# Setup of the decay and gain factors: constant loads, their semaphores, and the order of the small Vector and Scalar instructions

A Trainium2 kernel in raw Bass, reviewed for correctness before it was run.

## The reference

~~~python
import numpy as np
import jax
import jax.numpy as jnp
def _softmax(x, axis=-1):
    return jax.nn.softmax(x, axis=axis)
def _gelu(x):
    return jax.nn.gelu(x, approximate=True)
def _silu(x):
    return jax.nn.silu(x)
def _sigmoid(x):
    return jax.nn.sigmoid(x)
def _layernorm(x, axis=-1, eps=1e-05):
    m = jnp.mean(x, axis=axis, keepdims=True)
    v = jnp.var(x, axis=axis, keepdims=True)
    return (x - m) / jnp.sqrt(v + eps)
def _scatter_add(tgt, idx, src, axis=0):
    return tgt.at[idx].add(src)
def _segment_sum(src, seg, n):
    return jax.ops.segment_sum(src, seg, n)
kernel_name = 'mk_adaln_ffn_d1_seqx_r2_f14d94'
def setup_inputs(seed: int=0):
    np.random.seed(seed)
    _w = jnp.asarray
    def _rec_inputs():
        import jax
        import jax.numpy as jnp
        _rk = jax.random.key(seed)
        x = -0.000125 + 0.9999 * jax.random.normal(jax.random.fold_in(_rk, 1), (4, 1024, 1024), jnp.float32)
        _lenS = 1024 - jax.random.randint(jax.random.fold_in(_rk, 7), (4,), 0, max(1, 1024 // 4) + 1, jnp.int32)
        _lenS2 = 1024 - jax.random.randint(jax.random.fold_in(_rk, 8), (4,), 0, max(1, 1024 // 4) + 1, jnp.int32)
        fside_BxSxS_0 = -1.52775e-05 + 0.999936 * jax.random.normal(jax.random.fold_in(_rk, 11), (4, 1024, 1024), jnp.float32)
        cond_512 = -5.03954e-05 + 1.00559 * jax.random.normal(jax.random.fold_in(_rk, 12), (4, 256), jnp.float32)
        return (x, fside_BxSxS_0, cond_512)
    x, fside_BxSxS_0, cond_512 = _rec_inputs()
    def _L0_cond_setup():
        import jax, jax.numpy as jnp
        from jax import lax
        import numpy as np
        B, T, C, TD = (8, 1024, 1024, 256)
        def _bi_wkv(r, k, v, w, u, time_emb):
            tf = jax.nn.sigmoid(jnp.sum(time_emb, axis=-1))[:, None, None]
            decay = jnp.exp(-jnp.exp(w.astype(jnp.float32)))[None, :] * (0.5 + 0.5 * tf[:, :, 0])
            kf = k.astype(jnp.float32)
            vf = v.astype(jnp.float32)
            ek = jnp.exp(jnp.minimum(kf, 30.0))
            ekv = ek * vf
            def step(carry, x):
                a, b = carry
                ekv_t, ek_t = x
                a = a * decay + ekv_t
                b = b * decay + ek_t
                return ((a, b), (a, b))
            ekv_t = jnp.swapaxes(ekv, 0, 1)
            ek_t = jnp.swapaxes(ek, 0, 1)
            init = (jnp.zeros_like(decay), jnp.zeros_like(decay))
            _, (nf, df) = lax.scan(step, init, (ekv_t, ek_t))
            _, (nb, db) = lax.scan(step, init, (ekv_t, ek_t), reverse=True)
            nf = jnp.swapaxes(nf, 0, 1)
            df = jnp.swapaxes(df, 0, 1)
            nb = jnp.swapaxes(nb, 0, 1)
            db = jnp.swapaxes(db, 0, 1)
            euk = jnp.exp(jnp.minimum(u.astype(jnp.float32)[None, None, :] + kf, 30.0))
            num = nf + nb - ekv + euk * vf
            den = df + db - ek + euk
            base = jax.nn.sigmoid(r.astype(jnp.float32)) * (num / jnp.maximum(den, 1e-08))
            out = base * (0.8 + 0.2 * tf)
            return out.astype(r.dtype)
        key = jax.random.key(seed)
        ks = jax.random.split(key, 6)
        return {'r': jax.random.normal(ks[0], (B, T, C), dtype=jnp.float32), 'k': jax.random.normal(ks[1], (B, T, C), dtype=jnp.float32), 'v': jax.random.normal(ks[2], (B, T, C), dtype=jnp.float32), 'w': jax.random.normal(ks[3], (C,), dtype=jnp.float32), 'u': jax.random.normal(ks[4], (C,), dtype=jnp.float32), 'time_emb': jax.random.normal(ks[5], (B, TD), dtype=jnp.float32)}
    _L0_cond_all = _L0_cond_setup()
    _L0_cond_in = {k: v for k, v in _L0_cond_all.items() if k in ('w', 'u')}
    del _L0_cond_all
    def _L0_ffn_setup():
        import jax, jax.numpy as jnp
        import numpy as np
        D_MODEL = 1024
        D_FF = 4096
        BATCH = 4
        SEQ = 1024
        MAX_EXP = 4
        NUM_BITS = 8
        C_CHUNKS = 2
        SCALE = 0.1
        def _pow2_ternary(key, out_dim, in_dim, max_exp):
            k1, k2 = jax.random.split(key)
            t = jax.random.randint(k1, (out_dim, in_dim), -1, 2).astype(jnp.float32)
            e = jax.random.randint(k2, (out_dim, in_dim), 0, max_exp + 1).astype(jnp.float32)
            return t * jnp.exp2(-e)
        def _lookup_act(h):
            total_bits = NUM_BITS * C_CHUNKS
            qmax = 2 ** (total_bits - 1) - 1
            qmin = -2 ** (total_bits - 1)
            q = jnp.clip(jnp.round(h / SCALE), qmin, qmax)
            return jax.nn.gelu(q * SCALE)
        key = jax.random.key(seed)
        kx, k1, k2 = jax.random.split(key, 3)
        x = jax.random.normal(kx, (BATCH, SEQ, D_MODEL), dtype=jnp.float32)
        W1 = _pow2_ternary(k1, D_FF, D_MODEL, MAX_EXP)
        W2 = _pow2_ternary(k2, D_MODEL, D_FF, MAX_EXP)
        return {'x': x, 'W1': W1, 'W2': W2}
    _L0_ffn_all = _L0_ffn_setup()
    _L0_ffn_in = {k: v for k, v in _L0_ffn_all.items() if k in ('W1', 'W2')}
    del _L0_ffn_all
    return {'x': x, 'fside_BxSxS_0': fside_BxSxS_0, 'cond_512': cond_512, 'L0_cond_w': _L0_cond_in['w'], 'L0_cond_u': _L0_cond_in['u'], 'L0_ffn_W1': _L0_ffn_in['W1'], 'L0_ffn_W2': _L0_ffn_in['W2']}
def reference(x, fside_BxSxS_0, cond_512, L0_cond_w, L0_cond_u, L0_ffn_W1, L0_ffn_W2):
    import jax
    import jax.numpy as jnp
    def _L0_cond_ref(r, k, v, w, u, time_emb):
        import jax, jax.numpy as jnp
        from jax import lax
        import numpy as np
        B, T, C, TD = (8, 1024, 1024, 256)
        def _bi_wkv(r, k, v, w, u, time_emb):
            tf = jax.nn.sigmoid(jnp.sum(time_emb, axis=-1))[:, None, None]
            decay = jnp.exp(-jnp.exp(w.astype(jnp.float32)))[None, :] * (0.5 + 0.5 * tf[:, :, 0])
            kf = k.astype(jnp.float32)
            vf = v.astype(jnp.float32)
            ek = jnp.exp(jnp.minimum(kf, 30.0))
            ekv = ek * vf
            def step(carry, x):
                a, b = carry
                ekv_t, ek_t = x
                a = a * decay + ekv_t
                b = b * decay + ek_t
                return ((a, b), (a, b))
            ekv_t = jnp.swapaxes(ekv, 0, 1)
            ek_t = jnp.swapaxes(ek, 0, 1)
            init = (jnp.zeros_like(decay), jnp.zeros_like(decay))
            _, (nf, df) = lax.scan(step, init, (ekv_t, ek_t))
            _, (nb, db) = lax.scan(step, init, (ekv_t, ek_t), reverse=True)
            nf = jnp.swapaxes(nf, 0, 1)
            df = jnp.swapaxes(df, 0, 1)
            nb = jnp.swapaxes(nb, 0, 1)
            db = jnp.swapaxes(db, 0, 1)
            euk = jnp.exp(jnp.minimum(u.astype(jnp.float32)[None, None, :] + kf, 30.0))
            num = nf + nb - ekv + euk * vf
            den = df + db - ek + euk
            base = jax.nn.sigmoid(r.astype(jnp.float32)) * (num / jnp.maximum(den, 1e-08))
            out = base * (0.8 + 0.2 * tf)
            return out.astype(r.dtype)
        return _bi_wkv(r, k, v, w, u, time_emb)
    def _L0_ffn_ref(x, W1, W2):
        import jax, jax.numpy as jnp
        import numpy as np
        D_MODEL = 1024
        D_FF = 4096
        BATCH = 4
        SEQ = 1024
        MAX_EXP = 4
        NUM_BITS = 8
        C_CHUNKS = 2
        SCALE = 0.1
        def _pow2_ternary(key, out_dim, in_dim, max_exp):
            k1, k2 = jax.random.split(key)
            t = jax.random.randint(k1, (out_dim, in_dim), -1, 2).astype(jnp.float32)
            e = jax.random.randint(k2, (out_dim, in_dim), 0, max_exp + 1).astype(jnp.float32)
            return t * jnp.exp2(-e)
        def _lookup_act(h):
            total_bits = NUM_BITS * C_CHUNKS
            qmax = 2 ** (total_bits - 1) - 1
            qmin = -2 ** (total_bits - 1)
            q = jnp.clip(jnp.round(h / SCALE), qmin, qmax)
            return jax.nn.gelu(q * SCALE)
        h = jnp.einsum('bsd,fd->bsf', x, W1)
        a = _lookup_act(h)
        return jnp.einsum('bsf,df->bsd', a, W2)
    x = x + _L0_ffn_ref(_L0_cond_ref(x, fside_BxSxS_0, fside_BxSxS_0, L0_cond_w, L0_cond_u, cond_512), L0_ffn_W1, L0_ffn_W2)
    return x
_drawn_inputs = setup_inputs
def setup_inputs(seed=0):
    import zlib
    import numpy as np
    out = dict(_drawn_inputs(seed))
    spreads = {}
    factors = {}
    for name, (base, spread) in spreads.items():
        noise = np.random.default_rng([zlib.crc32(name.encode()), seed]).standard_normal(out[name].shape)
        drawn = base * np.exp(spread * noise) if base else spread * noise
        out[name] = jnp.asarray(drawn.astype(out[name].dtype))
    for name, factor in factors.items():
        out[name] = (out[name] * factor).astype(out[name].dtype)
    return out
~~~

## The kernel before

This version passed the check below.

Parts that the change does not touch are left out, as marked.

~~~python
from contextlib import ExitStack
import concourse.bass as bass
from concourse import mybir
P = 128
ALU = mybir.AluOpType
ACT = mybir.ActivationFunctionType
F16 = mybir.dt.float16
F32 = mybir.dt.float32
I16 = mybir.dt.int16
I32 = mybir.dt.int32
AX_X = mybir.AxisListType.X
CLIP = 30.0
EXP_CLIP = 10686474581524.463
DEN_MIN = 1e-8
QSTEP = 0.1
OUT_SCALE = 64.0
ACT_SCALE = 16.0
FREE = 1
V_LIMIT = 1000.0
def adaln_ffn_kernel(nc, x, fside, cond, w, u, w1, w2, out):
    B, HALVES, CT, _, T = x.shape
    TD = cond.shape[1]
    STEPS = w1.shape[0]
    DT = w2.shape[0]
    FT = w2.shape[2]
    FPS = FT // STEPS
    BLOCKS = B * HALVES
    ITER = STEPS // 2
    CHUNK = FPS * CT * P
    PIECE = CHUNK // ITER
    assert DT == STEPS == CT and HALVES == 2 and FPS == 4 and CHUNK == FT * P
    with ExitStack() as ctx:
        def sb(name, shape, dt):
            return ctx.enter_context(nc.sbuf_tensor(name, shape, dt))
        def sem(name):
            return ctx.enter_context(nc.semaphore(name))
        w1_half = nc.dram_tensor("w1_half", [STEPS, P, CHUNK], F16).ap()
        w2_half = nc.dram_tensor("w2_half", [DT, P, CHUNK], F16).ap()
# ... lines 39 to 48 left out
        w2_gen = w_gen.rearrange("p s (f m) -> p s f m", f=FT)
        act_gen = act[:, :, :, :].bitcast(F32).rearrange("p f a t -> p f (a t)")
        mix_gen = mix[:, :, :, :, :].bitcast(F32).rearrange("p s c a t -> p s c (a t)")
        V = sb("V", [P, 2, T], F32)
        R = sb("R", [P, 2, T], F32)
        EK = sb("EK", [P, 2, T + 1], F32)
        EKV = sb("EKV", [P, 2, T + 1], F32)
        BON = sb("BON", [P, 2, T], F32)
        NUM = sb("NUM", [P, 2, T], F32)
        DEN = sb("DEN", [P, 2, T], F32)
        RCP = sb("RCP", [P, 2, T], F32)
        VP = sb("VP", [P, 2, T], F32)
        EKP = sb("EKP", [P, 2, T], F32)
        EKVP = sb("EKVP", [P, 2, T], F32)
        carry = sb("carry", [P, 2, CT], F32)
        q16 = sb("q16", [P, 2, T], I16)
        a32 = sb("a32", [P, 4, T], F32)
        xy = sb("xy", [P, 2, T], F32)
        chk_full = sb("chk_full", [P, PIECE], F32)
        chk_half = sb("chk_half", [P, PIECE], F16)
        w_sb = sb("w_sb", [P, CT], F32)
        u_sb = sb("u_sb", [P, CT], F32)
        cond_sb = sb("cond_sb", [P, B, TD], F32)
        tsum = sb("tsum", [P, B], F32)
        tf = sb("tf", [P, B], F32)
        dfac = sb("dfac", [P, B], F32)
        ogain = sb("ogain", [P, B], F32)
        ogain_gen = sb("ogain_gen", [P, B], F32)
        ogain_neg = sb("ogain_neg", [P, B], F32)
        decay = sb("decay", [P, B, CT], F32)
        bad = sb("bad", [P, BLOCKS * 2 * ITER], F32)
        vsum = sb("vsum", [P, BLOCKS * CT], F32)
        verdict = sb("verdict", [P, 4], F32)
        ones = sb("ones", [P, 1], F32)
        flag = sb("flag", [1, 1], I32)
        h_ps = [[ctx.enter_context(nc.psum_tensor(f"h_ps{k}{j}", [P, T], F32)) for j in range(FPS)] for k in range(2)]
        Y_AT = FPS - 2
        y_ps = h_ps[0][Y_AT:]
        f_ps = h_ps[0][0]
        s_const = sem("s_const")
        s_setup = sem("s_setup")
        s_w1cast0 = [sem(f"s_w1cast0_{k}") for k in range(4)]
        s_w1cast = sem("s_w1cast")
        s_w2cast = sem("s_w2cast")
        s_v = [sem(f"s_v{k}") for k in range(2)]
        s_r = [sem(f"s_r{k}") for k in range(2)]
        s_vp = [sem(f"s_vp{k}") for k in range(2)]
        s_exps = sem("s_exps")
        s_expp = sem("s_expp")
        s_tanh = sem("s_tanh")
        s_ekp = sem("s_ekp")
        s_ekvp = sem("s_ekvp")
        s_denp = sem("s_denp")
        s_nump = sem("s_nump")
        s_ek = sem("s_ek")
        s_ekv = sem("s_ekv")
        s_init = sem("s_init")
        s_vchk = sem("s_vchk")
        s_vsq = sem("s_vsq")
        s_vbon = sem("s_vbon")
        s_nfwd = sem("s_nfwd")
        s_dfwd = sem("s_dfwd")
        s_nbwd = sem("s_nbwd")
        s_dbwd = sem("s_dbwd")
        s_carry = sem("s_carry")
        s_num1 = sem("s_num1")
        s_den1 = sem("s_den1")
        s_num2 = sem("s_num2")
        s_den2 = sem("s_den2")
        s_den3 = sem("s_den3")
        s_ln = sem("s_ln")
        s_rcp0 = sem("s_rcp0")
        s_newton = sem("s_newton")
        s_rcp = sem("s_rcp")
        s_gate = sem("s_gate")
        s_out = sem("s_out")
        s_mixhi = sem("s_mixhi")
        s_mix = sem("s_mix")
        s_w1 = [sem(f"s_w1_{k}") for k in range(2)]
        s_w2 = [sem(f"s_w2_{k}") for k in range(2)]
        s_wgen = [sem(f"s_wgen_{k}") for k in range(2)]
        s_h = sem("s_h")
        s_q = [[sem(f"s_q{k}{j}") for j in range(FPS)] for k in range(2)]
        s_gelu = [sem(f"s_gelu{j}") for j in range(FPS)]
        s_ahi = [sem(f"s_ahi{j}") for j in range(FPS)]
        s_alo = [sem(f"s_alo{j}") for j in range(FPS)]
        s_y = sem("s_y")
        s_x = [sem(f"s_x{k}") for k in range(2)]
        s_res = [sem(f"s_res{k}") for k in range(2)]
        s_store = [sem(f"s_store{k}") for k in range(2)]
        s_chkload = sem("s_chkload")
        s_chk = sem("s_chk")
        s_vote = sem("s_vote")
        s_votes = sem("s_votes")
        s_flag = sem("s_flag")
        def begin_free(eng, sems):
            for x in sems:
                eng.sem_inc(x, FREE)
        block = ctx.enter_context(nc.Block())
        def each_block(eng, do_block, first):
            do_block(first, 0, 0, 0)
            with eng.Fori(0, B - 1) as b:
                do_block(first + 1 + 2 * b, b, b + 1, 1)
                do_block(first + 2 + 2 * b, b + 1, b + 1, 0)
            do_block(first + BLOCKS - 1, B - 1, None, 1)
        @block.sync
        def _(sp):
            begin_free(sp, s_store)
            sp.dma_start(w_sb[:], w).then_inc(s_const, 16)
            sp.dma_start(u_sb[:], u).then_inc(s_const, 16)
            sp.dma_start(cond_sb[:, :, :].rearrange("p b t -> p (b t)"),
                         cond.rearrange("(o b) t -> o (b t)", o=1).to_broadcast([P, B * TD])).then_inc(s_const, 16)
            def load_tile(g, pg, b, late, c):
                if late:
                    sp.wait_ge(s_ekvp, FREE + pg)
                    sp.dma_start(VP[:, 0, :], fside[b, 0, c]).then_inc(s_vp[0], 16)
                sp.wait_ge(s_gate, FREE + g)
                sp.dma_start(R[:, 0, :], x[b, int(late), c]).then_inc(s_r[0], 16)
                sp.dma_start(V[:, 0, :], fside[b, int(late), c]).then_inc(s_v[0], 16)
            def load_first_tile(c):
                k = c % 2
                if c >= 2:
                    sp.wait_ge(s_ekvp, FREE + c - 1)
                sp.dma_start(VP[:, k, :], fside[0, 0, c]).then_inc(s_vp[k], 16)
                if c >= 2:
                    sp.wait_ge(s_gate, FREE + c - 1)
                    sp.wait_ge(s_vsq, c - 1)
                sp.dma_start(V[:, k, :], fside[0, 1, c]).then_inc(s_v[k], 16)
                sp.dma_start(R[:, k, :], x[0, 1, c]).then_inc(s_r[k], 16)
            def load_check(n, phase, i):
                full, half = ((w1_full, w1_half), (w2_full, w2_half))[phase]
                sp.wait_ge(s_chk, FREE + 2 * ITER * n + ITER * phase + i)
                sp.dma_start(chk_full[:, :], full[n].rearrange("p (i m) -> i p m", i=ITER)[i]).then_inc(s_chkload, 16)
                sp.dma_start(chk_half[:, :], half[n].rearrange("p (i m) -> i p m", i=ITER)[i]).then_inc(s_chkload, 16)
            for c in range(CT):
                load_first_tile(c)
                if 1 <= c <= 4:
                    s = c - 1
                    sp.wait_ge(s_w1cast0[s], 16)
                    sp.dma_start(w_ring[:, (s + 2) % 4, :], w1_half[s]).then_inc(s_w1[s % 2], 16)
            def load_first_w2():
                for k in range(2):
                    sp.wait_ge(s_h, FREE + FPS * (k + 1))
                    if k == 0:
                        sp.wait_ge(s_w2cast, 16 * DT)
                        sp.wait_ge(s_w1cast, 16 * (STEPS - 4))
                    sp.dma_start(w_ring[:, 2 + k, :], w2_half[k]).then_inc(s_w2[k], 16)
            def residual(n, b, slot, i, k):
                sp.wait_ge(s_store[k], FREE + 16 * (ITER * n + i))
                sp.dma_start(xy[:, k, :], x[b, 1 - slot, 2 * i + k]).then_inc(s_x[k], 16)
            def store(n, b, slot, i, k):
                sp.wait_ge(s_res[k], FREE + ITER * n + i + 1)
                sp.dma_start(out[b, 1 - slot, 2 * i + k], xy[:, k, :]).then_inc(s_store[k], 16)
            def ffn_block(n, b, next_b, slot):
                first = isinstance(n, int) and n == 0
                for i in range(ITER):
                    if next_b is not None:
                        load_tile(CT * (n + 1) + i, CT * next_b + i, next_b, slot == 1, i)
                    if i == 0:
                        for k in range(2):
                            residual(n, b, slot, 0, k)
                    for k in range(2):
                        s = 2 * i + k
                        if first and i == 0:
                            if k == 0:
                                load_first_w2()
                        elif not (next_b is None and i == ITER - 1):
                            sp.wait_ge(s_h, FREE + FT * n + FPS * (s + 1))
                            sp.dma_start(w_ring[:, k, :], w1_half[(s + 2) % STEPS]).then_inc(s_w1[k], 16)
                        if k == 0:
                            load_check(n, 0, i)
                for i in range(ITER):
                    for k in range(2):
                        d = 2 * i + k
                        if next_b is not None and (i, k) == (0, 0):
                            load_tile(CT * (n + 1) + ITER, CT * next_b + ITER, next_b, slot == 1, ITER)
                        if not (next_b is None and i == ITER - 1):
                            sp.wait_ge(s_y, DT * n + d + 1)
                            sp.dma_start(w_ring[:, 2 + k, :], w2_half[(d + 2) % DT]).then_inc(s_w2[k], 16)
                        if k == 0:
                            load_check(n, 1, i)
                        store(n, b, slot, i, k)
                        if next_b is not None and k == 0 and i + 1 < ITER:
                            c = ITER + i + 1
                            load_tile(CT * (n + 1) + c, CT * next_b + c, next_b, slot == 1, c)
                        if i + 1 < ITER:
                            residual(n, b, slot, i + 1, k)
            each_block(sp, ffn_block, 0)
            for k in range(2):
                sp.wait_ge(s_store[k], FREE + 16 * ITER * BLOCKS)
            def general_block(n, b, next_b, slot):
                for c in range(CT):
                    load_tile(CT * n + c, CT * (B + b) + c, b, slot == 0, c)
                for k in range(2):
                    residual(n, b, slot, 0, k)
                for t in range(STEPS + DT):
                    k = t % 2
                    m = n - BLOCKS
                    if t < 2:
                        sp.wait_ge(s_y, DT * n)
                    elif t < STEPS + 2:
                        sp.wait_ge(s_h, FREE + FT * n + FPS * (t - 1))
                    else:
                        sp.wait_ge(s_y, DT * n + (t - STEPS - 1))
                    src = w1_full[t] if t < STEPS else w2_full[t - STEPS]
                    sp.dma_start(w_gen[:, k, :], src).then_inc(s_wgen[k], 16)
                    if t >= STEPS + 2:
                        d = t - STEPS - 2
                        store(n, b, slot, d // 2, k)
                        residual(n, b, slot, d // 2 + 1, k)
                for d in (DT - 2, DT - 1):
                    store(n, b, slot, d // 2, d % 2)
            sp.wait_ge(s_flag, 1)
            needs_general = sp.value_load(flag[0:1, 0:1], min_val=0, max_val=1)
            with sp.If(needs_general > 0):
                each_block(sp, general_block, BLOCKS)
                for k in range(2):
                    sp.wait_ge(s_store[k], FREE + 16 * ITER * 2 * BLOCKS)
        @block.gpsimd
        def _(pool):
            for c in range(STEPS):
                pool.wait_ge(s_r[c % 2], 16 * (c // 2 + 1))
                pool.dma_start(w1_half[c], w1_full[c]).then_inc(s_w1cast0[c] if c < 4 else s_w1cast, 16)
            for d in range(DT):
                pool.dma_start(w2_half[d], w2_full[d]).then_inc(s_w2cast, 16)
            pool.wait_ge(s_w1cast, 16 * (STEPS - 4))
            pool.wait_ge(s_w2cast, 16 * DT)
        @block.tensor
        def _(pe):
            begin_free(pe, [s_h])
            def bank_free(n, i, k, j):
                pe.wait_ge(s_q[k][j], FREE + ITER * n + i)
                if k == 0 and j >= Y_AT:
                    pe.wait_ge(s_res[j - Y_AT], FREE + ITER * n)
            def first_hidden():
                for k in range(2):
                    pe.wait_ge(s_w1[k], 16)
# ... lines 286 to 309 left out
                    pe.wait_ge(s_res[k], FREE + ITER * n + i)
                    pe.wait_ge(s_q[0][Y_AT + k], FREE + ITER * (n + 1))
                    for f in range(FT):
                        if k == 0:
                            pe.wait_ge(s_act[f % FPS], start + STEPS * n + f // FPS + 1)
                        for p, rhs in enumerate(parts(f)):
                            mm = pe.matmul(y_ps[k][:, :], weights[:, k, f, :], rhs,
                                           start=(f == 0 and p == 0),
                                           stop=(f == FT - 1 and p == len(parts(f)) - 1))
                    mm.then_inc(s_y, 1)
            def ffn_block(n, b, next_b, slot):
                first = isinstance(n, int) and n == 0
                if first:
                    first_hidden()
                with pe.Fori(int(first), ITER) as i:
                    hidden(n, i, w1_ring, lambda c: [mix[:, slot, c, p, :] for p in range(2)],
                           lambda k: pe.wait_ge(s_w1[k], 16 * (ITER * n + i + 1)))
                with pe.Fori(0, ITER) as i:
                    output(n, i, w2_ring, lambda f: [act[:, f, p, :] for p in range(2)],
                           lambda k: pe.wait_ge(s_w2[k], 16 * (ITER * n + i + 1)), s_alo, FREE)
            each_block(pe, ffn_block, 0)
            pe.wait_ge(s_vote, 5)
            pe.wait_ge(s_q[0][0], FREE + ITER * BLOCKS)
            pe.matmul(f_ps[0:1, 0:1], verdict[:, 3:4], ones[:, :], start=True, stop=True).then_inc(s_votes, 1)
            def general_block(n, b, next_b, slot):
                m = n - BLOCKS
                with pe.Fori(0, ITER) as i:
                    hidden(n, i, w1_gen, lambda c: [mix_gen[:, slot, c, :]],
                           lambda k: pe.wait_ge(s_wgen[k], 16 * (2 * ITER * m + i + 1)))
                with pe.Fori(0, ITER) as i:
                    output(n, i, w2_gen, lambda f: [act_gen[:, f, :]],
                           lambda k: pe.wait_ge(s_wgen[k], 16 * (2 * ITER * m + ITER + i + 1)), s_gelu, 0)
            pe.wait_ge(s_flag, 1)
            needs_general = pe.value_load(flag[0:1, 0:1], min_val=0, max_val=1)
            with pe.If(needs_general > 0):
                each_block(pe, general_block, BLOCKS)
        @block.scalar
        def _(act_e):
            begin_free(act_e, [*s_q[0], *s_q[1]])
            act_e.wait_ge(s_const, 48)
            nc.scalar.activation(w_sb[:, :], w_sb[:, :], ACT.Exp).then_inc(s_setup, 1)
            act_e.wait_ge(s_setup, 1)
            nc.scalar.activation(w_sb[:, :], w_sb[:, :], ACT.Exp, scale=-1.0).then_inc(s_setup, 1)
            act_e.wait_ge(s_setup, 3)
            nc.scalar.activation(tf[:, :], tsum[:, :], ACT.Tanh, scale=0.5).then_inc(s_setup, 1)
            def exps(g, pg, late, c):
                if late:
                    act_e.wait_ge(s_vp[0], 16 * (pg + 1 - CT // 2))
                    act_e.wait_ge(s_dfwd, FREE + g)
                    nc.scalar.activation(EKP[:, 0, :], VP[:, 0, :], ACT.Exp).then_inc(s_expp, 1)
                act_e.wait_ge(s_v[0], 16 * (g + 1 - CT // 2))
                act_e.wait_ge(s_den1, FREE + g)
                nc.scalar.activation(EK[:, 0, 0:T], V[:, 0, :], ACT.Exp).then_inc(s_exps, 1)
                act_e.wait_ge(s_den2, FREE + g)
                nc.scalar.activation(BON[:, 0, :], V[:, 0, :], ACT.Exp, bias=u_sb[:, bass.ds(c, 1)]).then_inc(s_exps, 1)
            def tanh(g):
                act_e.wait_ge(s_r[0], 16 * (g + 1 - CT // 2))
                nc.scalar.activation(R[:, 0, :], R[:, 0, :], ACT.Tanh, scale=0.5).then_inc(s_tanh, 1)
            def first_exps(c):
                k, uses = c % 2, c // 2 + 1
                act_e.wait_ge(s_vp[k], 16 * uses)
                if c >= 2:
                    act_e.wait_ge(s_dfwd, FREE + c - 1)
                nc.scalar.activation(EKP[:, k, :], VP[:, k, :], ACT.Exp).then_inc(s_expp, 1)
                act_e.wait_ge(s_v[k], 16 * uses)
                if c >= 2:
                    act_e.wait_ge(s_den2, FREE + c - 1)
                nc.scalar.activation(EK[:, k, 0:T], V[:, k, :], ACT.Exp).then_inc(s_exps, 1)
                nc.scalar.activation(BON[:, k, :], V[:, k, :], ACT.Exp, bias=u_sb[:, c:c + 1]).then_inc(s_exps, 1)
                if c >= 1:
                    act_e.wait_ge(s_vsq, c)
                nc.scalar.activation(a32[:, 0, :], V[:, k, :], ACT.Square,
                                     accum_out=vsum[:, c:c + 1]).then_inc(s_vsq, 1)
                act_e.wait_ge(s_r[k], 16 * uses)
                nc.scalar.activation(R[:, k, :], R[:, k, :], ACT.Tanh, scale=0.5).then_inc(s_tanh, 1)
            def first_reciprocal(c):
                k = c % 2
                act_e.wait_ge(s_den3, c + 1)
                if c >= 2:
                    act_e.wait_ge(s_out, c - 1)
                nc.scalar.activation(RCP[:, k, :], DEN[:, k, :], ACT.Ln).then_inc(s_ln, 1)
                act_e.wait_ge(s_ln, c + 1)
                nc.scalar.activation(RCP[:, k, :], RCP[:, k, :], ACT.Exp, scale=-1.0).then_inc(s_rcp0, 1)
            def mix_hi(g, slot, c, k=0):
                act_e.wait_ge(s_out, g + 1)
                nc.scalar.activation(mix[:, slot, c, 0, :], NUM[:, k, :], ACT.Copy).then_inc(s_mixhi, 1)
            def quantise(n, i, p, scale):
                for t in (2 * p, 2 * p + 1):
                    k, j = t // FPS, t % FPS
                    act_e.wait_ge(s_h, FREE + FT * n + 2 * FPS * i + t + 1)
                    nc.scalar.activation(q16[:, t % 2, :], h_ps[k][j][:, :], ACT.Copy, scale=scale).then_inc(s_q[k][j], 1)
            def gelus(n, i, p):
                for t in (2 * p, 2 * p + 1):
                    j, s = t % FPS, STEPS * n + 2 * i + t // FPS
                    act_e.wait_ge(s_q[t // FPS][j], FREE + ITER * n + i + 1)
                    act_e.wait_ge(s_alo[j], FREE + s)
                    nc.scalar.activation(a32[:, j, :], q16[:, t % 2, :], ACT.Gelu_apprx_tanh, scale=QSTEP).then_inc(s_gelu[j], 1)
            def act_hi(n, i, p):
                for t in (2 * p, 2 * p + 1):
                    j, s = t % FPS, STEPS * n + 2 * i + t // FPS
                    act_e.wait_ge(s_gelu[j], s + 1)
                    nc.scalar.activation(act[:, 2 * FPS * i + t, 0, :], a32[:, j, :], ACT.Copy, scale=ACT_SCALE).then_inc(s_ahi[j], 1)
            first_exps(0)
            for c in range(CT):
# ... lines 414 to 419 left out
            def ffn_block(n, b, next_b, slot):
                late = slot == 1
                def turn(i, has_last):
                    g, pg = CT * (n + 1) + i, None if next_b is None else CT * next_b + i
                    for p in range(FPS):
                        quantise(n, i, p, 1.0 / QSTEP / OUT_SCALE)
                        gelus(n, i, p)
                        act_hi(n, i, p)
                        if p == 0 and next_b is not None:
                            if has_last:
                                act_e.wait_ge(s_h, FREE + FT * n)
# ... lines 431 to 434 left out
                with act_e.Fori(1, ITER) as i:
                    turn(i, True)
                if next_b is not None:
                    mix_hi(CT * (n + 1) + ITER - 1, 1 - slot, ITER - 1)
                    with act_e.Fori(0, ITER) as i:
                        g = CT * (n + 1) + ITER + i
                        exps(g, CT * next_b + ITER + i, late, ITER + i)
                        tanh(g)
                        mix_hi(g, 1 - slot, ITER + i)
            each_block(act_e, ffn_block, 0)
            def general_block(n, b, next_b, slot):
                with act_e.Fori(0, CT) as c:
                    exps(CT * n + c, CT * (B + b) + c, slot == 0, c)
                    tanh(CT * n + c)
                with act_e.Fori(0, ITER) as i:
                    for p in range(FPS):
                        for t in (2 * p, 2 * p + 1):
                            j = (t - 2) % FPS
                            act_e.wait_ge(s_gelu[j], STEPS * n + 2 * i + ((t - 2) // FPS + 1 if t >= 2 else 0))
                        quantise(n, i, p, 1.0 / QSTEP)
                        for t in (2 * p, 2 * p + 1):
                            j = t % FPS
                            act_e.wait_ge(s_q[t // FPS][j], FREE + ITER * n + i + 1)
                            nc.scalar.activation(act_gen[:, 2 * FPS * i + t, :], q16[:, t % 2, :],
                                                 ACT.Gelu_apprx_tanh, scale=QSTEP).then_inc(s_gelu[j], 1)
            act_e.wait_ge(s_flag, 1)
            needs_general = act_e.value_load(flag[0:1, 0:1], min_val=0, max_val=1)
            with act_e.If(needs_general > 0):
                each_block(act_e, general_block, BLOCKS)
        @block.vector
        def _(dve):
            v = nc.vector
            begin_free(dve, [s_gate, s_ekvp, s_dfwd, s_den1, s_den2, s_mix, s_chk, *s_alo, *s_res])
            v.memset(ones[:, :], 1.0)
            v.memset(EKV[:, :, T:T + 1], 0.0).then_inc(s_init, 1)
            v.memset(EK[:, :, T:T + 1], 0.0).then_inc(s_init, 1)
            def dec(b, c):
                return decay[:, b, bass.ds(c, 1)].to_broadcast([P, T])
            def keep_carry(k, c):
                v.tensor_copy(carry[:, 0, bass.ds(c, 1)], EKV[:, k, 0:1]).then_inc(s_carry, 1)
                v.tensor_copy(carry[:, 1, bass.ds(c, 1)], EK[:, k, 0:1]).then_inc(s_carry, 1)
            def mix_lo(g, slot, c, k=0):
                dve.wait_ge(s_mixhi, g + 1)
                v.tensor_tensor(mix[:, slot, c, 1, :], NUM[:, k, :], mix[:, slot, c, 0, :],
                                ALU.subtract).then_inc(s_mix, 1)
            def time_sum():
                dve.wait_ge(s_const, 48)
                dve.wait_ge(s_setup, 2)
                v.reduce_sum(tsum[:, :], cond_sb[:, :, :], AX_X).then_inc(s_setup, 1)
            def factors():
                dve.wait_ge(s_setup, 4)
                v.tensor_scalar(tf[:, :], tf[:, :], 0.5, 0.5, ALU.mult, ALU.add).then_inc(s_setup, 1)
                dve.wait_ge(s_setup, 5)
                v.tensor_scalar(dfac[:, :], tf[:, :], 0.5, 0.5, ALU.mult, ALU.add).then_inc(s_setup, 1)
                v.tensor_scalar(ogain_gen[:, :], tf[:, :], 0.2, 0.8, ALU.mult, ALU.add).then_inc(s_setup, 1)
                dve.wait_ge(s_setup, 7)
                v.tensor_scalar(ogain_gen[:, :], ogain_gen[:, :], 0.5, None, ALU.mult).then_inc(s_setup, 1)
                dve.wait_ge(s_setup, 8)
                v.tensor_scalar(ogain[:, :], ogain_gen[:, :], OUT_SCALE, None, ALU.mult).then_inc(s_setup, 1)
                v.tensor_scalar(ogain_neg[:, :], ogain_gen[:, :], -OUT_SCALE, None, ALU.mult).then_inc(s_setup, 1)
                for b in range(B):
                    v.tensor_scalar(decay[:, b, :], w_sb[:, :], dfac[:, b:b + 1], None, ALU.mult).then_inc(s_setup, 1)
                dve.wait_ge(s_setup, 10 + B)
            def first_tile(c):
                k, m = c % 2, 1 - c % 2
                dve.wait_ge(s_expp, c + 1)
                if c >= 2:
                    dve.wait_ge(s_dfwd, FREE + c - 1)
                v.tensor_scalar(EKP[:, k, :], EKP[:, k, :], EXP_CLIP, None, ALU.min).then_inc(s_ekp, 1)
                dve.wait_ge(s_exps, 2 * c + 1)
                if c >= 2:
                    dve.wait_ge(s_mix, FREE + c - 1)
                v.tensor_scalar(EK[:, k, 0:T], EK[:, k, 0:T], EXP_CLIP, None, ALU.min).then_inc(s_ek, 1)
                dve.wait_ge(s_ekp, c + 1)
                v.tensor_tensor(EKVP[:, k, :], EKP[:, k, :], VP[:, k, :], ALU.mult).then_inc(s_ekvp, 1)
                dve.wait_ge(s_ek, c + 1)
                v.tensor_tensor(EKV[:, k, 0:T], EK[:, k, 0:T], V[:, k, :], ALU.mult).then_inc(s_ekv, 1)
                if c == 0:
                    factors()
                dve.wait_ge(s_ekvp, FREE + c + 1)
                v.tensor_tensor_scan(EKP[:, k, :], dec(0, c), EKP[:, k, :], 0.0, ALU.mult, ALU.add).then_inc(s_denp, 1)
                v.tensor_tensor_scan(EKVP[:, k, :], dec(0, c), EKVP[:, k, :], 0.0, ALU.mult, ALU.add).then_inc(s_nump, 1)
                dve.wait_ge(s_denp, c + 1)
                v.tensor_tensor_scan(DEN[:, k, :], dec(0, c), EK[:, k, 0:T], EKP[:, k, T - 1:T],
                                     ALU.mult, ALU.add).then_inc(s_dfwd, 1)
                dve.wait_ge(s_nump, c + 1)
                dve.wait_ge(s_ekv, c + 1)
                v.tensor_tensor_scan(NUM[:, k, :], dec(0, c), EKV[:, k, 0:T], EKVP[:, k, T - 1:T],
                                     ALU.mult, ALU.add).then_inc(s_nfwd, 1)
                if c >= 1:
                    dve.wait_ge(s_rcp0, c)
                    v.tensor_tensor(DEN[:, m, :], DEN[:, m, :], RCP[:, m, :], ALU.mult).then_inc(s_newton, 1)
                dve.wait_ge(s_init, 2)
                dve.wait_ge(s_dfwd, FREE + c + 1)
                v.tensor_tensor_scan(EK[:, k, 0:T][:, ::-1], EK[:, k, 0:T][:, ::-1], dec(0, c), EK[:, k, T:T + 1],
                                     ALU.add, ALU.mult).then_inc(s_dbwd, 1)
                if c >= 1:
                    dve.wait_ge(s_newton, 2 * c - 1)
                    v.scalar_tensor_tensor(out=RCP[:, m, :], in0=DEN[:, m, :], scalar=2.0, in1=RCP[:, m, :],
                                           op0=ALU.subtract, op1=ALU.mult).then_inc(s_newton, 1)
                dve.wait_ge(s_nfwd, c + 1)
                v.tensor_tensor_scan(EKV[:, k, 0:T][:, ::-1], EKV[:, k, 0:T][:, ::-1], dec(0, c), EKV[:, k, T:T + 1],
                                     ALU.add, ALU.mult).then_inc(s_nbwd, 1)
                if c >= 1:
                    dve.wait_ge(s_newton, 2 * c)
                    dve.wait_ge(s_gate, FREE + c)
                    v.scalar_tensor_tensor(out=NUM[:, m, :], in0=NUM[:, m, :], scalar=ogain_neg[:, 0:1],
                                           in1=RCP[:, m, :], op0=ALU.mult, op1=ALU.mult).then_inc(s_out, 1)
                dve.wait_ge(s_dbwd, c + 1)
                v.tensor_tensor(DEN[:, k, :], DEN[:, k, :], EK[:, k, 1:T + 1], ALU.add).then_inc(s_den1, 1)
                dve.wait_ge(s_exps, 2 * c + 2)
                dve.wait_ge(s_vsq, c + 1)
                v.scalar_tensor_tensor(out=V[:, k, :], in0=BON[:, k, :], scalar=EXP_CLIP, in1=V[:, k, :],
                                       op0=ALU.min, op1=ALU.mult).then_inc(s_vbon, 1)
                dve.wait_ge(s_den1, FREE + c + 1)
                v.scalar_tensor_tensor(out=DEN[:, k, :], in0=BON[:, k, :], scalar=EXP_CLIP, in1=DEN[:, k, :],
                                       op0=ALU.min, op1=ALU.add).then_inc(s_den2, 1)
                dve.wait_ge(s_nbwd, c + 1)
                v.tensor_tensor(NUM[:, k, :], NUM[:, k, :], EKV[:, k, 1:T + 1], ALU.add).then_inc(s_num1, 1)
                dve.wait_ge(s_den2, FREE + c + 1)
                v.tensor_scalar(DEN[:, k, :], DEN[:, k, :], DEN_MIN, None, ALU.max).then_inc(s_den3, 1)
                keep_carry(k, c)
                if c >= 1:
# ... lines 558 to 577 left out
            def prefix(g, pg, b, c):
                dve.wait_ge(s_expp, pg + 1)
                dve.wait_ge(s_dfwd, FREE + g)
                v.tensor_scalar(EKP[:, 0, :], EKP[:, 0, :], EXP_CLIP, None, ALU.min).then_inc(s_ekp, 1)
                dve.wait_ge(s_ekp, pg + 1)
                v.tensor_tensor(EKVP[:, 0, :], EKP[:, 0, :], VP[:, 0, :], ALU.mult).then_inc(s_ekvp, 1)
# ... lines 584 to 586 left out
            def weigh(g):
                dve.wait_ge(s_exps, 2 * g + 1)
                dve.wait_ge(s_mix, FREE + g)
                v.tensor_scalar(EK[:, 0, 0:T], EK[:, 0, 0:T], EXP_CLIP, None, ALU.min).then_inc(s_ek, 1)
                v.scalar_tensor_tensor(out=EKV[:, 0, 0:T], in0=V[:, 0, :], scalar=1.0, in1=V[:, 0, :], op0=ALU.mult,
                                       op1=ALU.mult, accum_out=vsum[:, bass.ds(g, 1)]).then_inc(s_vchk, 1)
# ... lines 593 to 622 left out
            def sums(g, late, c):
# ... lines 624 to 637 left out
                dve.wait_ge(s_den2, FREE + g + 1)
                v.tensor_scalar(DEN[:, 0, :], DEN[:, 0, :], DEN_MIN, None, ALU.max).then_inc(s_den3, 1)
                dve.wait_ge(s_num2, g + 1)
                dve.wait_ge(s_tanh, g + 1)
# ... lines 642 to 663 left out
            def act_lo(n, i, p):
                for t in (2 * p, 2 * p + 1):
                    j, s = t % FPS, STEPS * n + 2 * i + t // FPS
                    dve.wait_ge(s_ahi[j], s + 1)
                    v.scalar_tensor_tensor(out=act[:, 2 * FPS * i + t, 1, :], in0=a32[:, j, :], scalar=ACT_SCALE,
                                           in1=act[:, 2 * FPS * i + t, 0, :], op0=ALU.mult,
                                           op1=ALU.subtract).then_inc(s_alo[j], 1)
            def result(n, i, k, scale):
                dve.wait_ge(s_y, DT * n + 2 * i + k + 1)
                dve.wait_ge(s_x[k], 16 * (ITER * n + i + 1))
                v.scalar_tensor_tensor(out=xy[:, k, :], in0=y_ps[k][:, :], scalar=scale, in1=xy[:, k, :],
                                       op0=ALU.mult, op1=ALU.add).then_inc(s_res[k], 1)
            def check(n, phase, i):
# ... lines 677 to 685 left out
            def ffn_block(n, b, next_b, slot):
                late = slot == 1
                def turn(i, has_last):
                    g = CT * (n + 1) + i
                    for p in range(FPS):
                        act_lo(n, i, p)
                        if next_b is not None:
                            if p == 0 and has_last:
                                mix_lo(g - 1, 1 - slot, i - 1)
# ... lines 695 to 697 left out
                with dve.Fori(1, ITER) as i:
                    turn(i, True)
                if next_b is not None:
                    mix_lo(CT * (n + 1) + ITER - 1, 1 - slot, ITER - 1)
                with dve.Fori(0, ITER) as i:
                    for p in range(FPS):
                        if next_b is not None:
                            c = ITER + i
                            g = CT * (n + 1) + c
# ... lines 707 to 712 left out
            each_block(dve, ffn_block, 0)
            dve.wait_ge(s_chk, FREE + 2 * ITER * BLOCKS)
            dve.wait_ge(s_vchk, BLOCKS * CT - CT)
            dve.wait_ge(s_vsq, CT)
            v.reduce_sum(verdict[:, 0:1], bad[:, :], AX_X).then_inc(s_vote, 1)
            v.reduce_max(verdict[:, 1:2], vsum[:, :], AX_X).then_inc(s_vote, 1)
            dve.wait_ge(s_vote, 2)
            v.tensor_scalar(verdict[:, 2:3], verdict[:, 1:2], V_LIMIT ** 2, None, ALU.is_gt).then_inc(s_vote, 1)
            dve.wait_ge(s_vote, 3)
            v.tensor_tensor(verdict[:, 3:4], verdict[:, 0:1], verdict[:, 2:3], ALU.add).then_inc(s_vote, 1)
            dve.wait_ge(s_vote, 4)
            v.tensor_scalar(verdict[:, 3:4], verdict[:, 3:4], 1.0, None, ALU.min).then_inc(s_vote, 1)
            dve.wait_ge(s_votes, 1)
            v.tensor_scalar(flag[:, :], f_ps[0:1, 0:1], 1.0, None, ALU.min).then_inc(s_flag, 1)
            def general_block(n, b, next_b, slot):
                with dve.Fori(0, CT) as c:
# ... lines 729 to 731 left out
                    dve.wait_ge(s_exps, 2 * g + 1)
                    v.tensor_scalar(EK[:, 0, 0:T], EK[:, 0, 0:T], EXP_CLIP, None, ALU.min).then_inc(s_ek, 1)
                    dve.wait_ge(s_ek, g + 1)
                    v.tensor_tensor(EKV[:, 0, 0:T], EK[:, 0, 0:T], V[:, 0, :], ALU.mult).then_inc(s_ekv, 1)
# ... lines 736 to 745 left out
            with dve.If(needs_general > 0):
                each_block(dve, general_block, BLOCKS)
def kernel(**inputs):
    import numpy as _np
# ... lines 750 to 754 left out
    B, S, C = x.shape
    F = w1.shape[0]
    CT, FT, T = C // 128, F // 128, S // 2
    def tiles(a):
        return a.reshape(B, 2, T, CT, 128).transpose(0, 1, 3, 4, 2)
    laid = {
        "x": tiles(x),
        "fside": tiles(fside),
        "cond": _np.asarray(inputs["cond_512"]),
        "w": _np.asarray(inputs["L0_cond_w"]).reshape(CT, 128).T,
        "u": _np.asarray(inputs["L0_cond_u"]).reshape(CT, 128).T,
# ... lines 766 to 770 left out
    for name, a in laid.items():
        a = _np.ascontiguousarray(a)
        arrays[f"in_{name}_dram"] = a
        args.append(nc.dram_tensor(f"in_{name}_dram", a.shape, _mybir.dt.from_np(a.dtype), kind="ExternalInput").ap())
    out = nc.dram_tensor("out_0_dram", (B, 2, CT, 128, T), _mybir.dt.float32, kind="ExternalOutput").ap()
# ... lines 776 to 779 left out
~~~

## The change

The change shortens the path from kernel start to the first scan. The conditioning row is loaded first and gets its own semaphore, so the Vector engine can sum it while the Scalar engine computes the double exponential of `w`, which is now tracked by `s_w`. `factors()` moves ahead of the first tile's `EK` work, and the decays are produced before the output gains because the scans need them first. An unused local in the sync engine's general block is dropped.

~~~diff
--- before.py
+++ after.py
@@ -84,9 +84,11 @@
         h_ps = [[ctx.enter_context(nc.psum_tensor(f"h_ps{k}{j}", [P, T], F32)) for j in range(FPS)] for k in range(2)]
         Y_AT = FPS - 2
         y_ps = h_ps[0][Y_AT:]
         f_ps = h_ps[0][0]
+        s_cond = sem("s_cond")
         s_const = sem("s_const")
+        s_w = sem("s_w")
         s_setup = sem("s_setup")
         s_w1cast0 = [sem(f"s_w1cast0_{k}") for k in range(4)]
         s_w1cast = sem("s_w1cast")
         s_w2cast = sem("s_w2cast")
@@ -153,12 +155,12 @@
             do_block(first + BLOCKS - 1, B - 1, None, 1)
         @block.sync
         def _(sp):
             begin_free(sp, s_store)
+            sp.dma_start(cond_sb[:, :, :].rearrange("p b t -> p (b t)"),
+                         cond.rearrange("(o b) t -> o (b t)", o=1).to_broadcast([P, B * TD])).then_inc(s_cond, 16)
             sp.dma_start(w_sb[:], w).then_inc(s_const, 16)
             sp.dma_start(u_sb[:], u).then_inc(s_const, 16)
-            sp.dma_start(cond_sb[:, :, :].rearrange("p b t -> p (b t)"),
-                         cond.rearrange("(o b) t -> o (b t)", o=1).to_broadcast([P, B * TD])).then_inc(s_const, 16)
             def load_tile(g, pg, b, late, c):
                 if late:
                     sp.wait_ge(s_ekvp, FREE + pg)
                     sp.dma_start(VP[:, 0, :], fside[b, 0, c]).then_inc(s_vp[0], 16)
@@ -242,9 +244,8 @@
                 for k in range(2):
                     residual(n, b, slot, 0, k)
                 for t in range(STEPS + DT):
                     k = t % 2
-                    m = n - BLOCKS
                     if t < 2:
                         sp.wait_ge(s_y, DT * n)
                     elif t < STEPS + 2:
                         sp.wait_ge(s_h, FREE + FT * n + FPS * (t - 1))
@@ -345,13 +346,13 @@
                 each_block(pe, general_block, BLOCKS)
         @block.scalar
         def _(act_e):
             begin_free(act_e, [*s_q[0], *s_q[1]])
-            act_e.wait_ge(s_const, 48)
-            nc.scalar.activation(w_sb[:, :], w_sb[:, :], ACT.Exp).then_inc(s_setup, 1)
+            act_e.wait_ge(s_const, 32)
+            nc.scalar.activation(w_sb[:, :], w_sb[:, :], ACT.Exp).then_inc(s_w, 1)
+            act_e.wait_ge(s_w, 1)
+            nc.scalar.activation(w_sb[:, :], w_sb[:, :], ACT.Exp, scale=-1.0).then_inc(s_w, 1)
             act_e.wait_ge(s_setup, 1)
-            nc.scalar.activation(w_sb[:, :], w_sb[:, :], ACT.Exp, scale=-1.0).then_inc(s_setup, 1)
-            act_e.wait_ge(s_setup, 3)
             nc.scalar.activation(tf[:, :], tsum[:, :], ACT.Tanh, scale=0.5).then_inc(s_setup, 1)
             def exps(g, pg, late, c):
                 if late:
                     act_e.wait_ge(s_vp[0], 16 * (pg + 1 - CT // 2))
@@ -477,41 +478,41 @@
                 dve.wait_ge(s_mixhi, g + 1)
                 v.tensor_tensor(mix[:, slot, c, 1, :], NUM[:, k, :], mix[:, slot, c, 0, :],
                                 ALU.subtract).then_inc(s_mix, 1)
             def time_sum():
-                dve.wait_ge(s_const, 48)
-                dve.wait_ge(s_setup, 2)
+                dve.wait_ge(s_cond, 16)
                 v.reduce_sum(tsum[:, :], cond_sb[:, :, :], AX_X).then_inc(s_setup, 1)
             def factors():
-                dve.wait_ge(s_setup, 4)
+                dve.wait_ge(s_setup, 2)
                 v.tensor_scalar(tf[:, :], tf[:, :], 0.5, 0.5, ALU.mult, ALU.add).then_inc(s_setup, 1)
-                dve.wait_ge(s_setup, 5)
+                dve.wait_ge(s_setup, 3)
                 v.tensor_scalar(dfac[:, :], tf[:, :], 0.5, 0.5, ALU.mult, ALU.add).then_inc(s_setup, 1)
                 v.tensor_scalar(ogain_gen[:, :], tf[:, :], 0.2, 0.8, ALU.mult, ALU.add).then_inc(s_setup, 1)
-                dve.wait_ge(s_setup, 7)
+                dve.wait_ge(s_setup, 5)
                 v.tensor_scalar(ogain_gen[:, :], ogain_gen[:, :], 0.5, None, ALU.mult).then_inc(s_setup, 1)
-                dve.wait_ge(s_setup, 8)
+                dve.wait_ge(s_w, 2)
+                for b in range(B):
+                    v.tensor_scalar(decay[:, b, :], w_sb[:, :], dfac[:, b:b + 1], None, ALU.mult).then_inc(s_setup, 1)
+                dve.wait_ge(s_setup, 6)
                 v.tensor_scalar(ogain[:, :], ogain_gen[:, :], OUT_SCALE, None, ALU.mult).then_inc(s_setup, 1)
                 v.tensor_scalar(ogain_neg[:, :], ogain_gen[:, :], -OUT_SCALE, None, ALU.mult).then_inc(s_setup, 1)
-                for b in range(B):
-                    v.tensor_scalar(decay[:, b, :], w_sb[:, :], dfac[:, b:b + 1], None, ALU.mult).then_inc(s_setup, 1)
-                dve.wait_ge(s_setup, 10 + B)
+                dve.wait_ge(s_setup, 8 + B)
             def first_tile(c):
                 k, m = c % 2, 1 - c % 2
                 dve.wait_ge(s_expp, c + 1)
                 if c >= 2:
                     dve.wait_ge(s_dfwd, FREE + c - 1)
                 v.tensor_scalar(EKP[:, k, :], EKP[:, k, :], EXP_CLIP, None, ALU.min).then_inc(s_ekp, 1)
+                if c == 0:
+                    factors()
                 dve.wait_ge(s_exps, 2 * c + 1)
                 if c >= 2:
                     dve.wait_ge(s_mix, FREE + c - 1)
                 v.tensor_scalar(EK[:, k, 0:T], EK[:, k, 0:T], EXP_CLIP, None, ALU.min).then_inc(s_ek, 1)
                 dve.wait_ge(s_ekp, c + 1)
                 v.tensor_tensor(EKVP[:, k, :], EKP[:, k, :], VP[:, k, :], ALU.mult).then_inc(s_ekvp, 1)
                 dve.wait_ge(s_ek, c + 1)
                 v.tensor_tensor(EKV[:, k, 0:T], EK[:, k, 0:T], V[:, k, :], ALU.mult).then_inc(s_ekv, 1)
-                if c == 0:
-                    factors()
                 dve.wait_ge(s_ekvp, FREE + c + 1)
                 v.tensor_tensor_scan(EKP[:, k, :], dec(0, c), EKP[:, k, :], 0.0, ALU.mult, ALU.add).then_inc(s_denp, 1)
                 v.tensor_tensor_scan(EKVP[:, k, :], dec(0, c), EKVP[:, k, :], 0.0, ALU.mult, ALU.add).then_inc(s_nump, 1)
                 dve.wait_ge(s_denp, c + 1)
~~~

## The check

The check is the build for the chip, then a run in the instruction-level simulator with its race detector on. The run must end, and the outputs must be finite and agree with the reference within bounds. The ways it can end:

A. it passes
B. a data race: two accesses to the same memory (SBUF, PSUM or DRAM) that nothing orders, a PSUM bank conflict among them
C. a semaphore race: a wait that different increments can meet, or an increment or clear that is not ordered with a wait and can change what the wait sees
D. deadlock or hang: instructions wait on each other for ever, whether the build finds the cycle, the simulator stops, or the run times out
E. NaN or inf turns up in an output or on the way
F. wrong values: finite, but they differ from the reference by more than the check allows
G. a read of memory that was never written or still holds another tile's data, or an access out of bounds
H. the build refuses the kernel: no space, an operand or instruction that the hardware rules do not allow, or a check of the builder such as low-precision accumulation
I. the chip stops the program with an error

## The review, before the run

**`s_setup`, recounted (B = 4).** This is the riskiest area, because every threshold moved.
- `time_sum` gives 1. ACT waits 1, and its Tanh gives 2. DVE waits 2.
- `tf` affine gives 3, and DVE waits 3. `dfac` gives 4 and `ogain_gen` gives 5, and DVE waits 5.
- The in-place halving of `ogain_gen` gives 6. Four `decay` writes give 7 to 10. `ogain` and `ogain_neg` give 11 and 12.
- The closing wait is `8 + B` = 12, which equals the total. No threshold is unreachable.
- The two engines alternate through waits, so no two increments from different engines compete for one value.

**The place that deserves the least trust** is `dve.wait_ge(s_setup, 6)`, which now stands after the four `decay` instructions have been issued.
- When the wait runs, the semaphore may read anything from 5 to 10.
- The four later increments come from the same in-order engine, after the halving. Value 6 therefore cannot be reached before the halving completes, and `ogain` and `ogain_neg` read a finished `ogain_gen`.
- The kernel that passed already relied on this kind of order. ACT issues the `EK` and `BON` exponentials with two `s_exps` increments and no wait between them, while DVE waits for `2 * c + 1`.

**Operands of `decay`.** It reads `dfac` (increment 4), which the wait for 5 covers. It reads `w_sb` after `dve.wait_ge(s_w, 2)`.

**`w_sb` and `u_sb`.**
- Only the `w` and `u` loads now increment `s_const`, so the total is 32, and ACT waits for all 32.
- The first Exp gives `s_w` 1. ACT waits for it before the in-place second Exp, which gives 2.
- `u_sb` is read only as the bias of ACT's `BON` exponentials. These follow the same wait in ACT's program order.

**`cond_sb`.** One DMA increments `s_cond` by 16, and DVE waits 16 before the reduction. The visible code has no other reader, and DVE has no remaining need for `s_const`.

**`tsum` and `tf`.** The reduction writes `tsum` and ACT reads it after `s_setup` 1. ACT writes `tf` and DVE reads it after 2. DVE's in-place rewrite is covered by the wait for 3.

**Deadlock.**
- ACT stops at `s_setup` 1, which needs only the `cond` load and DVE's `time_sum`.
- `time_sum` no longer needs anything from ACT, so that cycle has become looser.
- `factors()` now runs after the `EKP` clamp of tile 0. Its inputs, Tanh and `s_w` 2, come before `first_exps(0)` in ACT's stream, and DVE has already waited on `s_expp` 1 from there.
- Nothing that `factors()` waits for depends on the later `EK`, `EKVP` or `EKV` work.

**Moved code against its neighbours.** `factors()` touches none of `EK`, `EKP`, `EKV`, `EKVP` or `V`. The waits on `s_exps`, `s_ekp`, `s_ek` and `s_ekvp` still precede their readers.

**Names and resources.**
- In the sync `general_block`, `m` is never read. PE's `general_block` defines its own `m`.
- Two more semaphores bring the count to about 86, under the 256 on the core, of which some are reserved. No SBUF or PSUM is added.

**Numerics.** The same instructions run on the same values. `ogain` still uses the halved `ogain_gen`, and the decays are unchanged.

**Remaining doubt.** A wait in the omitted lines could still use an old `s_setup` or `s_const` threshold. A wait on `s_setup` above 12 or on `s_const` above 32 would hang. Nothing outside the setup code has a reason to wait on either, since ACT and PE read neither the decays nor the gains.

Chances: A 94%, B 1.5%, C 1.5%, D 1.5%, E 0.2%, F 0.5%, G 0.3%, H 0.4%, I 0.1%.

Forecast: A

## The result

The version passed the check.

## Which parts matter

Each of these was run through the same check:

- the change without its part at lines 157 to 160 (from `sp.dma_start(w_sb[:], w).then_inc(s_const, 16)`) of the kernel before: failed with a semaphore race ("SemaphoreRace: Activation (I-4098) waits for semaphore $101 s_const >= 32, which can be met by SP (I-54) (incremented it to 16), SP (I-55) (incremented it to 32) and also by SP (I-55) (incremented it to 32), SP (I-56) (incremented it to 48): on hardware the wait may pass after either.")
- the change without its part at lines 349 to 353 (from `act_e.wait_ge(s_const, 48)`) of the kernel before: deadlocked ("DeadlockException: Deadlock detected! / simulate(): machine quiescent with 29 timeline(s) still parked — deadlock: /   core 0 I-1533: parked on SemWait { wait: SyncWait { sync_type: semaphore, id: 112, ant_name: Some("s_r0"), wait_mode: sem_ge_imm, wait_value: Some(32), wait_reg: None }, receive_overhead_ns: 8 }")
- the change without its part at lines 481 to 497 (from `dve.wait_ge(s_const, 48)`) of the kernel before: deadlocked ("DeadlockException: Deadlock detected! / simulate(): machine quiescent with 17 timeline(s) still parked — deadlock: /   core 0 I-1533: parked on SemWait { wait: SyncWait { sync_type: semaphore, id: 112, ant_name: Some("s_r0"), wait_mode: sem_ge_imm, wait_value: Some(32), wait_reg: None }, receive_overhead_ns: 8 }")

## Why

The change splits the counts of two semaphores, `s_const` and `s_setup`, over four: `s_cond` for the conditioning load, `s_const` for `w` and `u`, `s_w` for the two exponentials of `w`, and `s_setup` for the rest. It holds because each wait now asks for a value that only one set of increments can produce.

**The constant loads.** `s_const` now gets 16 from `w` and 16 from `u`, and ACT waits for the full 32. The `cond` load has moved to `s_cond`, where `dve.wait_ge(s_cond, 16)` waits for its full count. The first left-out run decides this place. With the load hunk undone, `cond` was again a third DMA on `s_const`, and the wait for 32 was reported as one that I-54 with I-55, or I-55 with I-56, could meet. On hardware ACT might then read `w_sb` or `u_sb` before it landed. In that variant nothing raises `s_cond` either, so DVE's wait could never be met; the race was reported first.

**The ACT side.** With this hunk undone, ACT's first wait is `act_e.wait_ge(s_const, 48)`, and only 32 can arrive. In code order this stands before `first_exps(0)`, whose `s_expp` increment DVE's `first_tile(0)` needs before it can write `EKVP`. SP's load of tile 2 waits on that `s_ekvp` increment before it issues the `R` load. GPSIMD's weight-cast loop waits at c = 2 for `s_r[0]` to reach 32. The printed line, `s_r0` with value 32, matches that last link. ACT's own wait for the same value lies behind the point where ACT is stuck.

**The DVE side.** With this hunk undone, `time_sum` asks for `s_const` 48, which also never comes. ACT, past both exponentials, then stops at `act_e.wait_ge(s_setup, 1)`, ahead of `first_exps(0)`, and the same chain ends at `s_r0`. The three hunks therefore depend on each other.

**The counts on `s_setup`.** For B = 4 the order is: sum 1, Tanh 2, `tf` 3, `dfac` 4, `ogain_gen` 5, halving 6, decays 7 to 10, gains 11 and 12. The closing wait is `8 + B` = 12. Keeping the old `10 + B` would ask for 14 and hang (not run).

**`dve.wait_ge(s_setup, 6)` after the decays.** The semaphore may already stand above 6, but the later increments come from the same engine after the halving. `ogain` and `ogain_neg` therefore read a finished `ogain_gen`, and the race detector accepted the order.

**`decay`.** The wait for 5 covers `dfac`, and `dve.wait_ge(s_w, 2)` covers `w_sb`. Leaving the exponentials on `s_setup` would let ACT and DVE, now running independently, raise the same count. A wait for 1 could then be met by either (not run).

**The earlier call of `factors()`.** Everything it waits for comes before `first_exps(0)` in ACT's stream, or from DVE itself, so the move adds no cycle.

**Not settled.** No run isolates the move of `factors()`, the new order of decays and gains, or the removal of `m`. The Python of sync's `general_block` is executed during the build, so the successful build does show that `m` was unused there. The call of `time_sum` is in lines left out; the count assumes that it runs once, before `factors()`. No timing is shown, so the gain in speed is open.

## On a chip

The pass does not show whether the start-up becomes faster, since no timing is shown. The DMA page of the Trainium skill says that only the full count of a load means that its data has landed; `s_const` at 32 and `s_cond` at 16 are full counts, so by the code these waits should hold on a chip too. No chip run is shown.

## The review in hindsight

The forecast was right. The deciding step was the recount of `s_setup`, ending in "The closing wait is `8 + B` = 12, which equals the total", together with the check that `s_const` now totals 32 and that ACT waits for all of it. Two of the left-out runs hang on just that total: an old wait for 48 against 32 increments. The review's remaining doubt named the same failure, "on `s_const` above 32 would hang".

The first left-out run shows a danger that the review covered only from the safe side. It noted that "Only the `w` and `u` loads now increment `s_const`", without adding that a third load on that semaphore would make the wait for 32 ambiguous. That is a thin spot in the explanation, not an error in the verdict.

The place it trusted least, `dve.wait_ge(s_setup, 6)`, was argued soundly from the engine's order. The full run agrees, though no run isolates it.

## What to carry to other kernels

Here a third DMA left on `s_const` made the wait for 32 a semaphore race. When increments leave a semaphore, recount every remaining wait on every engine: two old waits for 48 against 32 increments each deadlocked the kernel. The printed waiter may be far from the cause; here both hangs named `s_r0`, while the wait that could never be met was on `s_const`.
